# A change to a kernel

A Trainium2 kernel in Tile for eight cores. Each change is traced through the code before it is run; then its result is given, and at the end why.

## The inputs

From the reference program:

~~~python
kernel_name = 'mk_audio_tower_d1_tok_audfeat256_r4_b3420e'
~~~

The reference program's inputs, by name, type and shape, before any split over the cores:

~~~text
x: bfloat16 [64, 256, 128]
L0_tok_filt: bfloat16 [8, 128]
L0_tok_W_k: bfloat16 [1024, 64]
L0_tok_b_k: bfloat16 [64]
L0_attn_x_mix: bfloat16 [6, 64]
L0_attn_W_r: bfloat16 [64, 64]
L0_attn_W_k: bfloat16 [64, 64]
L0_attn_W_v: bfloat16 [64, 64]
L0_attn_W_o: bfloat16 [64, 64]
L0_attn_A_w: bfloat16 [64, 64]
L0_attn_B_w: bfloat16 [64, 64]
L0_attn_b_w: bfloat16 [64]
L0_attn_A_a: bfloat16 [64, 64]
L0_attn_B_a: bfloat16 [64, 64]
L0_attn_b_a: bfloat16 [64]
L0_attn_A_g: bfloat16 [64, 128]
L0_attn_B_g: bfloat16 [128, 64]
L0_attn_k_k: bfloat16 [64]
L0_attn_k_a: bfloat16 [64]
L0_attn_r_k: bfloat16 [64]
L0_attn_gn_w: bfloat16 [64]
L0_attn_gn_b: bfloat16 [64]
L0_ffn_gamma: bfloat16 [64]
L0_ffn_beta: bfloat16 [64]
L0_ffn_Wr: bfloat16 [64, 8]
L0_ffn_br: bfloat16 [8]
L0_ffn_W1: bfloat16 [8, 64, 128]
L0_ffn_b1: bfloat16 [8, 128]
L0_ffn_W2: bfloat16 [8, 128, 64]
L0_ffn_b2: bfloat16 [8, 64]
~~~

## The kernel

This version passes the check below.

~~~python
import numpy as np
import ml_dtypes
import concourse.bass as bass
from concourse import mybir
F32 = mybir.dt.float32
F16 = mybir.dt.float16
BF16 = mybir.dt.bfloat16
I32 = mybir.dt.int32
U16 = mybir.dt.uint16
ACT = mybir.ActivationFunctionType
OP = mybir.AluOpType
DECAY_SCALE = -0.6065306597126334
KSH = 56.0 * float(np.log(2.0))
NLEV = 7
def _bc(ap, dim, n):
    shape = list(ap.shape)
    shape[dim] = n
    return ap.broadcast_to(shape)
def input_shard_spec():
    return {"x": (("core_a", "core_b", "hbm"), None, None)}
def _consts():
    i = np.arange(128)
    ident = np.eye(128)
    half = (i[:, None] // 64) == (i[None, :] // 64)
    cblk = np.eye(128) - half / 64.0
    tri = (i[:, None] <= i[None, :]) * 1.0
    avg2 = np.zeros((128, 2))
    avg2[:64, 0] = 1 / 64.0
    avg2[64:, 1] = 1 / 64.0
    ones = np.full((128, 128), 1 / 128.0)
    blk = half * 1.0
    c64 = np.eye(64) - 1 / 64.0
    cdup = np.tile(c64, (2, 2))
    idup = np.tile(np.eye(64), (2, 2))
    d8 = (i[:, None] // 8 == np.arange(8)[None, :]) * 1.0
    pack = np.concatenate([ident, cblk, tri, ones, blk, cdup, idup, avg2, d8], axis=1).astype(np.float16)
    strict = (i[:, None] < i[None, :]) * 1
    incl = (i[:, None] <= i[None, :]) * 1
    maskA = np.concatenate([strict, incl, strict, incl], axis=1).astype(np.uint16)
    lev = []
    for n in range(NLEV):
        s = 1 << n
        j = np.array([c for c in range(128) if (c // s) % 2 == 0])
        m = ((i[:, None] // (2 * s)) == (j[None, :] // (2 * s))) & ((i[:, None] // s) % 2 == 1)
        lev.append(m.astype(np.uint16))
    masks = np.concatenate([maskA] + lev, axis=1)
    return pack, masks
def kernel(tc, ins, outs):
    nc = tc.nc
    out = outs[0]
    pack, masks = _consts()
    c_pack = nc.inline_tensor(pack, name="cpack")
    c_id = nc.inline_tensor(np.eye(128).astype(ml_dtypes.bfloat16), name="cid")
    c_mask = nc.inline_tensor(masks, name="cmask")
    c_fill = nc.inline_tensor(np.tile(np.eye(128), (1, 8)).astype(np.float16), name="cfill")
    A = lambda n: ins["L0_attn_" + n]
    Fn = lambda n: ins["L0_ffn_" + n]
    x = ins["x"]
    SHARE = {"he0": ("big", 2), "he1": ("big", 2)}
    for a, b in (("og", "t1"), ("amt", "sgt"), ("r16", "tw"), ("sqo", "sqk"), ("sqh", "sqk"), ("h2s", "asb"), ("yg", "tw"), ("repa", "rep"),
                 ("repo", "rep"), ("reph", "rep"), ("gt6", "gt"), ("gt7", "gt"), ("svb", "gt"), ("sq", "sqk"), ("repk", "sgt")):
        SHARE[a] = (b, 1)
    for e in range(8):
        for hh in range(2):
            SHARE[f"zs{hh}{e}"] = ("zs", 5)
    ZP = ((2, 0, 2, 0), (0, 0, 0, 2))
    with tc.sbuf_pool(name="const", bufs=1) as cp, tc.sbuf_pool(name="work", bufs=1) as work, tc.psum_pool(
        name="ps0", bufs=3
    ) as pp0, tc.psum_pool(name="ps1", bufs=3) as pp1, tc.psum_pool(name="ps2", bufs=2) as pp2:
        pools = [pp0, pp1, pp2]
        def psq(q, shape, dt=F32):
            return pools[q].tile(shape, dt, name=f"ps{q}", tag=f"ps{q}")
        def ctile(shape, dt, name):
            return cp.tile(shape, dt, name=name)
        xtok = [ctile([128, 2, 4, 128], BF16, f"xtok{q}") for q in range(2)]
        def xload(q, eng):
            for hh in range(2):
                eng.dma_start(
                    out=xtok[q][:, hh], in_=x[4 * hh + 2 * q : 4 * hh + 2 * q + 2, :, :].flatten().rearrange("(p f) -> p f", p=128)
                )
        identb = ctile([128, 128], BF16, "identb")
        wk = ctile([128, 8, 64], BF16, "wk")
        filt = ctile([8, 128], BF16, "filt")
        cpk = ctile([128, pack.shape[1]], F16, "cpk")
        NBIG = 7
        ident, cblk, tri, ones128, blkc, cdup, idup = (cpk[:, 128 * k : 128 * k + 128] for k in range(NBIG))
        avg2f = cpk[:, 128 * NBIG : 128 * NBIG + 2]
        d8 = cpk[0:64, 128 * NBIG + 2 : 128 * NBIG + 10]
        wall = ctile([64, 8, 64], BF16, "wall")
        aat = ctile([64, 64], BF16, "aat")
        ba = ctile([64, 64], BF16, "ba")
        bsrc = ctile([64, 5, 64], BF16, "bsrc")
        mk = ctile([128, 512 + 64 * NLEV], U16, "mk")
        xload(0, nc.sync)
        nc.scalar.dma_start(out=identb[:], in_=c_id[:, :])
        nc.scalar.dma_start(out=filt[:], in_=ins["L0_tok_filt"][:, :])
        nc.scalar.dma_start(out=wk[:], in_=ins["L0_tok_W_k"][:, :].rearrange("(f d) k -> d f k", f=8))
        xload(1, nc.sync)
        nc.sync.dma_start(out=cpk[:], in_=c_pack[:, :])
        nc.sync.dma_start(out=aat[:], in_=A("A_a")[:, :])
        nc.sync.dma_start(out=ba[:], in_=A("B_a")[:, :])
        nc.sync.dma_start(out=wall[:, 1], in_=A("A_w")[:, :])
        nc.sync.dma_start(out=wall[:, 2], in_=A("W_k")[:, :])
        nc.sync.dma_start(out=wall[:, 0], in_=A("W_r")[:, :])
        nc.sync.dma_start(out=wall[:, 3], in_=A("W_v")[:, :])
        nc.sync.dma_start(out=bsrc[:, 0], in_=A("B_w")[:, :])
        nc.sync.dma_start(out=mk[:], in_=c_mask[:, :])
        nc.sync.dma_start(out=wall[:, 6:8], in_=A("A_g")[:, :].rearrange("k (g m) -> k g m", g=2))
        nc.sync.dma_start(out=bsrc[:, 1:3], in_=A("B_g")[:, :].rearrange("(g k) m -> k g m", g=2))
        nc.sync.dma_start(out=bsrc[:, 3], in_=A("W_o")[:, :])
        NA = 9
        vrowa = ctile([NA, 128], BF16, "vrowa")
        vb = lambda ap: _bc(ap.unsqueeze(1), 1, 2)
        mix = A("x_mix")
        nc.gpsimd.dma_start(out=vrowa[0:5, :], in_=vb(mix[0:5, :]))
        nc.gpsimd.dma_start(out=vrowa[5:6, :], in_=vb(mix[3:4, :]))
        nc.gpsimd.dma_start(out=vrowa[6:8, :], in_=vb(_bc(mix[5:6, :], 0, 2)))
        nc.gpsimd.dma_start(out=vrowa[8:9, :], in_=vb(ins["L0_tok_b_k"][:].unsqueeze(0)))
        VN = [A("b_a"), A("k_k"), A("k_a"), A("r_k"), A("gn_w"), A("gn_b"), Fn("gamma"), Fn("beta")]
        NV = len(VN)
        vrow = ctile([NV, 128], BF16, "vrow")
        for k, v in enumerate(VN):
            nc.gpsimd.dma_start(out=vrow[k : k + 1, :], in_=vb(v[:].unsqueeze(0)))
        V_BA, V_KK, V_KA, V_RK, V_GW, V_GB, V_GAM, V_BET = range(NV)
        bwrow = ctile([128, 128], BF16, "bwrow")
        nc.gpsimd.dma_start(out=bwrow[:], in_=_bc(_bc(A("b_w")[:].unsqueeze(0).unsqueeze(1), 0, 128), 1, 2))
        w1 = ctile([128, 8, 128], BF16, "w1")
        w2 = ctile([128, 8, 64], BF16, "w2")
        b1r = ctile([8, 128], BF16, "b1r")
        w1bd = ctile([128, 2, 8, 128], F16, "w1bd")
        wr = ctile([128, 8], BF16, "wr")
        brb = ctile([128, 8], BF16, "brb")
        b2r = ctile([64, 64], BF16, "b2r")
        xT = [ctile([128, 2, 520], BF16, f"xT{q}") for q in range(2)]
        Asb = [work.tile([128, 4, 8, 128], F16, name=f"Asb{q}", tag=f"big_{q}", bufs=2) for q in range(2)]
        Esb = [[[ctile([128, 4, 128], F16, f"Esb{q}{hh}_{n}") for n in range(NLEV)] for hh in range(2)] for q in range(2)]
        XX = [[ctile([128, 1152], F16, f"XX{q}{hh}") for hh in range(2)] for q in range(2)]
        S0 = [ctile([128, 2, 128], BF16, f"S0{q}") for q in range(2)]
        E2 = [ctile([128, 4, 130], BF16, f"E2{q}") for q in range(2)]
        hs = [ctile([128, 2, 258], F16, f"hs{q}") for q in range(2)]
        hcp = [ctile([128, 512], F16, f"hcp{q}") for q in range(2)]
        xnb = [ctile([128, 512], F16, f"xn{q}") for q in range(2)]
        ygs_ = [ctile([128, 512], F16, f"ygs{q}") for q in range(2)]
        c2 = lambda t: t[:, 0:496].rearrange("p (a b) -> p a b", a=2)
        ysb = [[ctile([128, 4, 64], BF16, f"ysb{q}{hh}") for hh in range(2)] for q in range(2)]
        wbd = ctile([128, 2, 8, 128], F16, "wbd")
        bd = ctile([128, 5, 128], F16, "bd")
        kc = ctile([128, 2], F32, "kc")
        dum = work.tile([128, 512], F16, name="dum", tag="ygb_1", bufs=1)
        nc.vector.memset(dum[:], 0.0)
        nc.vector.memset(xT[0][:, :, 512:520], 0.0)
        nc.vector.memset(xT[1][:, :, 512:520], 0.0)
        nc.vector.memset(kc[:, 0:1], KSH)
        nc.vector.memset(kc[:, 1:2], -KSH)
        for q in range(2):
            nc.vector.memset(hs[q][:, :, 0:1], 0.0)
        act0 = ctile([128, 1], F32, "act0")
        nc.scalar.activation(act0[:], kc[:, 0:1], ACT.Tanh)
        nc.vector.memset(wbd[:], 0.0)
        nc.vector.memset(bd[:], 0.0)
        def fill(q, n):
            for hh in range(2):
                if n < 0:
                    nc.sync.dma_start(out=XX[q][hh][:, 0:1024], in_=c_fill[:, :])
                else:
                    nc.sync.dma_start(out=Esb[q][hh][n][:], in_=c_fill[:, 0:512].rearrange("p (k i) -> p k i", k=4))
        def warm(n):
            wp = psq(2, [128, 512])
            for _ in range(n):
                nc.tensor.matmul(wp[:], lhsT=dum[:, 0:128], rhs=dum[:], start=True, stop=True)
        filtT = ctile([128, 8], BF16, "filtT")
        wc = ctile([128, 8, 64], F16, "wc")
        def xtrans(q):
            tps = []
            for hh in range(2):
                tp = psq(q, [128, 4, 128], BF16)
                for j in range(4):
                    nc.tensor.transpose(tp[:, j], xtok[q][:, hh, j], identb[:])
                tps.append(tp)
            return tps
        def xcopy(q, tps, engs):
            for hh in range(2):
                dst = xT[q][:, hh, 0:512].rearrange("d (p j) -> d j p", j=4)
                (nc.vector.tensor_copy if engs[hh] == "v" else nc.scalar.copy)(dst, tps[hh][:])
        def wtq(q, shape, dt, name):
            tag, n = SHARE.get(name, (name, 1))
            return work.tile(shape, dt, name=f"{name}_{q}", tag=f"{tag}_{q}", bufs=n)
        reps = {}
        def rs_stats(q, sq, nm):
            st = psq(q, [128, 4, 2])
            for c in range(4):
                nc.tensor.matmul(st[:, c], lhsT=sq[:, 128 * c : 128 * c + 128], rhs=avg2f, start=True, stop=True)
            return st
        def rs_steps(q, st, scale, eps, op, nm, wide=False):
            xx = wtq(q, [128, 8], F32, "nx" + nm)
            yy = wtq(q, [128, 8], F32, "ny" + nm)
            tt = wtq(q, [128, 8], F32, "nt" + nm)
            uu = wtq(q, [128, 8], F32, "nu" + nm)
            rep = wtq(q, [128, 8], F32 if wide else F16, "rp" + nm)
            reps[q, nm] = rep
            V = nc.vector
            return [
                lambda: V.tensor_scalar(xx[:], st[:].rearrange("p a b -> p (a b)"), scale, eps, OP.mult, op),
                lambda: V.tensor_scalar(yy[:].bitcast(I32), xx[:].bitcast(I32), -0.5, 1597463007.0, OP.mult, OP.add),
                lambda: V.tensor_mul(tt[:], yy[:], yy[:]),
                lambda: V.tensor_mul(tt[:], tt[:], xx[:]),
                lambda: V.tensor_scalar(uu[:], tt[:], 0.375, -1.25, OP.mult, OP.add),
                lambda: V.tensor_mul(uu[:], uu[:], tt[:]),
                lambda: V.scalar_tensor_tensor(rep[:], uu[:], 1.875, yy[:], OP.add, OP.mult),
            ]
        def rs_bcast(q, nm, wide=False):
            rep = reps[q, nm]
            bc = psq(q, [128, 512])
            for c in range(4):
                for k in range(2):
                    nc.tensor.matmul(
                        bc[64 * k : 64 * k + 64, 128 * c : 128 * c + 128], lhsT=_bc(rep[:, 2 * c + k : 2 * c + k + 1], 1, 64),
                        rhs=ident32[:] if wide else ident, start=True, stop=True,
                    )
            return bc
        vec8 = ctile([128, NA], F32, "vec8")
        h_ = [work.tile([128, 512], F16, name=f"h_{q}", tag=f"h_{q}", bufs=1) for q in range(2)]
        aaT = ctile([64, 64], BF16, "aaT")
        vcab = ctile([64, 2, 64], F16, "vcab")
        rm = ctile([64, 2], F32, "rm")
        wm = ctile([64, 2, 8, 64], F16, "wm")
        vec = ctile([128, NV], F32, "vec")
        nkk = ctile([128, 4], F32, "nkk")
        col = lambda k: vec[:, k : k + 1]
        bsf = ctile([64, 4, 64], F16, "bsf")
        rkbd = ctile([128, 128], F16, "rkbd")
        ident32 = ctile([128, 128], F32, "ident32")
        def conv_mm(q, hp, lo, hi):
            for k in range(lo, hi):
                f, hh = divmod(k, 2)
                nc.tensor.matmul(
                    hp[64 * hh : 64 * hh + 64], lhsT=wc[:, f], rhs=xT[q][:, hh, f : f + 512],
                    start=(f == 0), stop=(f == 7),
                )
        def relu(q, hp):
            nc.scalar.activation(h_[q][:], hp[:], ACT.Relu, bias=vec8[:, 8:9])
            nc.gpsimd.tensor_copy(c2(hcp[q]), h_[q][:].rearrange("p (a b) -> p a b", a=2)[:, :, 0:248])
        def center(q):
            hc = psq(q, [128, 512])
            nc.tensor.matmul(hc[:], lhsT=cblk, rhs=h_[q][:], start=True, stop=True)
            sq = wtq(q, [128, 512], BF16, "sq")
            nc.scalar.activation(sq[:], hc[:], ACT.Square)
            return sq
        def hsmul(q, bc):
            nc.vector.tensor_tensor(
                out=hs[q][:, :, 1:257], in0=h_[q][:].rearrange("p (a b) -> p a b", a=2),
                in1=bc[:].rearrange("p (a b) -> p a b", a=2), op=OP.mult,
            )
        def wmul(lo, hi, src):
            nc.vector.tensor_tensor(
                out=wm[:, 1, lo:hi], in0=src, in1=_bc(vec8[0:64, lo:hi].unsqueeze(2), 2, 64), op=OP.mult
            )
            nc.vector.tensor_sub(wm[:, 0, lo:hi], src, wm[:, 1, lo:hi])
        def wprod(d, lo, hi):
            wps = psq(2, [128, hi - lo, 64])
            nc.tensor.matmul(
                wps[:].rearrange("p a b -> p (a b)"), lhsT=cdup[0:64],
                rhs=wm[:, d, lo:hi].rearrange("p a b -> p (a b)"), start=True, stop=True,
            )
            return wps
        def wstore(d, lo, hi, wps):
            nc.scalar.copy(wbd[0:64, d, lo:hi, 0:64], wps[0:64])
            nc.scalar.copy(wbd[64:128, d, lo:hi, 64:128], wps[64:128])
        P = [{}, {}]
        def proj_q(q, k, pq):
            pr = psq(pq, [128, 2, 256])
            nc.tensor.matmul(pr[:], lhsT=wbd[:, 0, k], rhs=hs[q][:, :, 1:257], start=True, stop=False)
            nc.tensor.matmul(pr[:], lhsT=wbd[:, 1, k], rhs=hs[q][:, :, 0:256], start=False, stop=True)
            return pr[:].rearrange("p a b -> p (a b)")
        def pairs_q(q, m, hh, pq):
            sl = slice(64 * hh, 64 * hh + 64)
            am = psq(pq, [128, 4, 128])
            src = P[q]["bt"] if m < 2 else P[q]["kt"]
            ar = P[q]["ar"]
            for c in range(2):
                for p in range(2):
                    cg = 2 * p + c
                    nc.tensor.matmul(
                        am[:, 2 * c + p], lhsT=src[sl, 128 * cg : 128 * cg + 128], rhs=ar[sl, cg, m % 2],
                        start=True, stop=True,
                    )
            msk = _bc(mk[:, 128 * m : 128 * m + 128].unsqueeze(1), 1, 4)
            if m % 2 == 0:
                nc.vector.copy_predicated(Asb[q][:, m, 4 * hh : 4 * hh + 4], msk, am[:])
                return
            amt = wtq(q, [128, 4, 128], F32, "amt")
            nc.scalar.copy(amt[:], am[:])
            nc.gpsimd.affine_select(
                out=Asb[q][:, m, 4 * hh : 4 * hh + 4], in_=amt[:], pattern=[[0, 4], [1, 128]], compare_op=OP.is_ge,
                fill=0.0, base=0, channel_multiplier=-1,
            )
        v4 = lambda t: t.rearrange("p (a b) -> p a b", a=4)
        def s_w(q):
            pw = proj_q(q, 1, q)
            tw = P[q]["tw"] = wtq(q, [128, 512], F16, "tw")
            nc.scalar.activation(tw[:], pw, ACT.Tanh)
        def s_k(q):
            pk = proj_q(q, 2, q)
            sqk = P[q]["sqk"] = wtq(q, [128, 512], BF16, "sqk")
            nc.scalar.activation(sqk[:], pk, ACT.Square, scale=col(V_KK))
            P[q]["pk"] = pk
        def s_ksb(q):
            ksb = P[q]["ksb"] = wtq(q, [128, 512], F16, "ksb")
            nc.scalar.copy(ksb[:], P[q]["pk"])
        def s_p2(q):
            tw = P[q]["tw"]
            p2 = psq(q, [128, 4, 128])
            for c in range(4):
                nc.tensor.matmul(p2[:, c], lhsT=tw[:, 128 * c : 128 * c + 128], rhs=bd[:, 0], start=True, stop=False)
                nc.tensor.matmul(p2[:, c], lhsT=ones128, rhs=bwrow[:], start=False, stop=True)
            sgt = P[q]["sgt"] = wtq(q, [128, 4, 128], F32, "sgt")
            nc.scalar.activation(sgt[:], p2[:], ACT.Tanh, scale=0.5)
        def s_sg(q):
            sg = P[q]["sg"] = wtq(q, [128, 4, 128], F16, "sg")
            nc.vector.tensor_scalar(sg[:], P[q]["sgt"][:], 0.5, 0.5, OP.mult, OP.add)
            cum = P[q]["cum"] = psq(q, [128, 4, 128])
            for c in range(4):
                nc.tensor.matmul(cum[:, c], lhsT=sg[:, c], rhs=tri, start=True, stop=True)
        def s_exp(q):
            cum = P[q]["cum"]
            E3 = P[q]["E3"] = wtq(q, [128, 512], BF16, "E3")
            nc.scalar.activation(
                E3[:], cum[:].rearrange("p a b -> p (a b)"), ACT.Exp, bias=kc[:, 1:2], scale=-DECAY_SCALE
            )
            nc.scalar.activation(E2[q][:, :, 1:129], cum[:], ACT.Exp, bias=kc[:, 0:1], scale=DECAY_SCALE)
        def s_a(q):
            pa = proj_q(q, 4, q)
            ath = wtq(q, [128, 512], F16, "ath")
            nc.scalar.activation(ath[:], pa, ACT.Tanh, bias=nkk[:, 3:4], scale=0.5)
            asb = P[q]["asb"] = wtq(q, [128, 512], F16, "asb")
            nc.gpsimd.tensor_scalar(asb[:], ath[:], -0.5, -0.5, OP.mult, OP.add)
            t1 = P[q]["t1"] = wtq(q, [128, 512], F16, "t1")
            nc.gpsimd.tensor_scalar(t1[:], ath[:], nkk[:, 2:3], nkk[:, 1:2], OP.mult, OP.add)
        def s_st(q):
            st = rs_stats(q, P[q]["sqk"], "k")
            P[q]["nk"] = rs_steps(q, st, 64.0, 1e-24, OP.max, "k", wide=True)
        def s_nk(q, lo, hi):
            for f in P[q]["nk"][lo:hi]:
                f()
        def s_bck(q):
            P[q]["bck"] = rs_bcast(q, "k", True)
        def s_kf(q):
            kf = P[q]["kf"] = wtq(q, [128, 512], F16, "kf")
            nc.vector.tensor_mul(kf[:], P[q]["ksb"][:], P[q]["t1"][:])
        def s_kkn(q):
            D = P[q]
            kkn = D["kkn"] = wtq(q, [128, 512], F16, "kkn")
            nc.vector.scalar_tensor_tensor(kkn[:], D["ksb"][:], nkk[:, 0:1], D["bck"][:], OP.mult, OP.mult)
            aab = wtq(q, [128, 512], F16, "aab")
            nc.vector.tensor_mul(aab[:], kkn[:], D["asb"][:])
            bt = D["bt"] = wtq(q, [128, 512], BF16, "bt")
            nc.vector.tensor_mul(bt[:], aab[:], D["E3"][:])
            ar = D["ar"] = wtq(q, [128, 4, 2, 128], BF16, "ar")
            nc.vector.tensor_mul(ar[:, :, 0], v4(kkn[:]), E2[q][:, :, 0:128])
        def s_kt(q):
            kt = P[q]["kt"] = wtq(q, [128, 512], BF16, "kt")
            nc.vector.tensor_mul(kt[:], P[q]["kf"][:], P[q]["E3"][:])
        def s_ar1(q):
            D = P[q]
            pr = proj_q(q, 0, 2)
            r16 = wtq(q, [128, 512], F16, "r16")
            nc.scalar.copy(r16[:], pr)
            nc.vector.tensor_mul(D["ar"][:, :, 1], v4(r16[:]), E2[q][:, :, 1:129])
            rk = D["rk"] = wtq(q, [128, 512], F16, "rk")
            nc.gpsimd.tensor_mul(rk[:], r16[:], D["kf"][:])
        for q in range(2):
            nc.gpsimd.memset(Asb[q][:, 0].bitcast(F32), 0.0)
            nc.gpsimd.memset(S0[q][:], 0.0)
            nc.gpsimd.memset(E2[q][:, :, 0:1], 2.0**56)
        ET = mybir.EngineType
        with tc.manual_schedule(engines={ET.PE, ET.Activation, ET.DVE}):
            warm(5)
            tp0 = xtrans(0)
            xcopy(0, tp0, "vs")
            warm(2)
            fps = psq(1, [128, 8], BF16)
            nc.tensor.transpose(fps[:], filt[:], identb[0:8, 0:8])
            nc.vector.tensor_copy(filtT[:], fps[:])
            nc.vector.tensor_tensor(out=wc[:], in0=wk[:], in1=_bc(filtT[:].unsqueeze(2), 2, 64), op=OP.mult)
            tp1 = xtrans(1)
            xcopy(1, tp1, "vs")
            hp0 = psq(0, [128, 512])
            conv_mm(0, hp0, 0, 16)
            vps8 = psq(2, [128, NA], BF16)
            nc.tensor.transpose(vps8[:], vrowa[:], identb[0:NA, 0:NA])
            nc.vector.tensor_copy(vec8[:], vps8[:])
            relu(0, hp0)
            hp1 = psq(1, [128, 512])
            conv_mm(1, hp1, 0, 2)
            aps = psq(2, [64, 64], BF16)
            nc.tensor.transpose(aps[:], aat[:], identb[0:64, 0:64])
            nc.vector.tensor_copy(aaT[:], aps[:])
            conv_mm(1, hp1, 2, 6)
            abps = psq(2, [64, 64])
            nc.tensor.matmul(abps[:], lhsT=aaT[:], rhs=ba[:], start=True, stop=True)
            nc.vector.tensor_copy(vcab[:, 1], abps[:])
            sq0 = center(0)
            wmul(0, 4, wall[:, 0:4])
            conv_mm(1, hp1, 6, 10)
            st0 = rs_stats(0, sq0, "a")
            stp = rs_steps(0, st0, 1.0, 1e-5, OP.add, "a")
            wmul(4, 5, vcab[:, 1:2])
            w0 = wprod(0, 0, 5)
            w1_ = wprod(1, 0, 5)
            for f in stp:
                f()
            conv_mm(1, hp1, 10, 16)
            wstore(0, 0, 5, w0)
            bc0 = rs_bcast(0, "a")
            hsmul(0, bc0)
            wstore(1, 0, 5, w1_)
            relu(1, hp1)
            bps_ = psq(2, [128, 64])
            nc.tensor.matmul(bps_[:], lhsT=idup[0:64], rhs=bsrc[:, 0], start=True, stop=True)
            nc.vector.tensor_copy(bd[0:64, 0, 0:64], bps_[0:64])
            nc.vector.tensor_copy(bd[64:128, 0, 64:128], bps_[64:128])
            vps = psq(2, [128, NV], BF16)
            nc.tensor.transpose(vps[:], vrow[:], identb[0:NV, 0:NV])
            nc.vector.tensor_copy(vec[:], vps[:])
            nc.vector.tensor_scalar(nkk[:, 0:1], col(V_KK), -1.0, None, OP.mult)
            nc.vector.tensor_scalar(nkk[:, 1:2], col(V_KA), -0.5, 1.0, OP.mult, OP.add)
            nc.vector.tensor_scalar(nkk[:, 2:3], col(V_KA), 0.5, None, OP.mult)
            nc.vector.tensor_scalar(nkk[:, 3:4], col(V_BA), 0.5, None, OP.mult)
            s_w(0)
            nc.vector.tensor_copy(ident32[:], ident)
            sq1 = center(1)
            s_k(0)
            s_p2(0)
            st1 = rs_stats(1, sq1, "a")
            stp1 = rs_steps(1, st1, 1.0, 1e-5, OP.add, "a")
            s_ksb(0)
            s_st(0)
            s_a(0)
            for f in stp1[0:3]:
                f()
            s_nk(0, 0, 1)
            stp1[3]()
            s_nk(0, 1, 2)
            stp1[4]()
            s_nk(0, 2, 3)
            stp1[5]()
            s_nk(0, 3, 4)
            stp1[6]()
            bc1 = rs_bcast(1, "a")
            s_nk(0, 4, 5)
            s_sg(0)
            s_nk(0, 5, 7)
            s_exp(0)
            hsmul(1, bc1)
            nc.vector.reduce_sum(rm[:, 0:1], wall[:, 3], axis=mybir.AxisListType.X)
            nc.vector.tensor_scalar(rm[:, 0:1], rm[:, 0:1], -1.0 / 64, None, OP.mult)
            nc.vector.tensor_scalar(vcab[:, 0], wall[:, 3], rm[:, 0:1], None, OP.add)
            wmul(5, 6, vcab[:, 0:1])
            wmul(6, 8, wall[:, 6:8])
            s_w(1)
            s_bck(0)
            s_k(1)
            s_kf(0)
            s_kkn(0)
            s_p2(1)
            s_st(1)
            pairs_q(0, 0, 0, 0)
            s_nk(1, 0, 1)
            pairs_q(0, 0, 1, 0)
            s_a(1)
            s_nk(1, 1, 2)
            s_sg(1)
            w0 = wprod(0, 5, 8)
            w1_ = wprod(1, 5, 8)
            s_nk(1, 2, 5)
            s_exp(1)
            s_ksb(1)
            s_nk(1, 5, 7)
            s_bck(1)
            wstore(0, 5, 8, w0)
            wstore(1, 5, 8, w1_)
            s_kf(1)
            s_kkn(1)
            pairs_q(1, 0, 0, 1)
            pairs_q(1, 0, 1, 1)
        nc.gpsimd.tensor_scalar(rkbd[:], blkc, col(V_RK), 0.0, OP.mult, OP.add)
        def gprep():
            nc.vector.reduce_sum(rm[:, 1:2], bsrc[:, 3], axis=mybir.AxisListType.X)
            nc.vector.tensor_scalar(rm[:, 1:2], rm[:, 1:2], -1.0 / 64, None, OP.mult)
            nc.vector.tensor_copy(bsf[:, 0:3], bsrc[:, 1:4])
            nc.vector.tensor_scalar(bsf[:, 3], bsrc[:, 3], rm[:, 1:2], None, OP.add)
            bps4 = psq(2, [128, 4, 64])
            nc.tensor.matmul(
                bps4[:].rearrange("p a b -> p (a b)"), lhsT=idup[0:64], rhs=bsf[:].rearrange("p a b -> p (a b)"),
                start=True, stop=True,
            )
            nc.vector.tensor_copy(bd[0:64, 1:5, 0:64], bps4[0:64])
            nc.scalar.copy(bd[64:128, 1:5, 64:128], bps4[64:128])
        for n in range(-1, NLEV):
            for q in range(2):
                fill(q, n)
        for q in range(2):
            for m in (2,):
                nc.gpsimd.memset(Asb[q][:, m].bitcast(F32), 0.0)
        for hh in range(2):
            sl = slice(64 * hh, 64 * hh + 64)
            nc.gpsimd.dma_start(out=w1[sl], in_=Fn("W1")[:, :, :].rearrange("e d h -> d e h"))
            nc.gpsimd.dma_start(out=wr[sl], in_=Fn("Wr")[:, :])
            nc.gpsimd.memset(w1bd[64 - 64 * hh : 128 - 64 * hh, hh], 0.0)
        nc.gpsimd.dma_start(out=w2[:], in_=Fn("W2")[:, :, :].rearrange("e h d -> h e d"))
        nc.gpsimd.dma_start(out=b1r[:], in_=Fn("b1")[:, :])
        nc.gpsimd.dma_start(out=brb[:], in_=_bc(Fn("br")[:].unsqueeze(0), 0, 128))
        nc.gpsimd.dma_start(out=b2r[:], in_=_bc(Fn("b2")[:, :].unsqueeze(0), 0, 8))
        for q in range(2):
            for t in (hcp[q], xnb[q], ygs_[q]):
                nc.gpsimd.memset(t[:, 496:512], 0.0)
        ffn = []
        def ffn_prep():
            for hh in range(2):
                sl = slice(64 * hh, 64 * hh + 64)
                nc.gpsimd.tensor_scalar(w1bd[sl, hh], w1[sl], vec[sl, V_GAM : V_GAM + 1], 0.0, OP.mult, OP.add)
            betb = ctile([128, 1], BF16, "betb")
            nc.vector.tensor_copy(betb[:], col(V_BET))
            bps = psq(2, [128, 8])
            for e in range(8):
                nc.tensor.matmul(bps[:, e : e + 1], lhsT=w1[0:64, e], rhs=betb[0:64], start=True, stop=True)
            b1ps = psq(2, [128, 8], BF16)
            nc.tensor.transpose(b1ps[:], b1r[:], identb[0:8, 0:8])
            b1s = ctile([128, 8], F32, "b1s")
            nc.vector.tensor_copy(b1s[:], b1ps[:])
            b1c = ctile([128, 8], F32, "b1c")
            nc.vector.tensor_tensor(out=b1c[:], in0=bps[:], in1=b1s[:], op=OP.add)
            betf = ctile([64, 128], BF16, "betf")
            nc.vector.tensor_copy(betf[:], _bc(betb[0:64], 1, 128))
            rps = psq(2, [128, 8])
            nc.tensor.matmul(rps[:], lhsT=betf[:], rhs=wr[0:64], start=True, stop=True)
            brc = ctile([128, 8], F32, "brc")
            nc.vector.tensor_tensor(out=brc[:], in0=rps[:], in1=brb[:], op=OP.add)
            wrbd = ctile([128, 2, 8], F16, "wrbd")
            nc.gpsimd.memset(wrbd[:], 0.0)
            for hh in range(2):
                sl = slice(64 * hh, 64 * hh + 64)
                nc.gpsimd.tensor_scalar(wrbd[sl, hh], wr[sl], vec[sl, V_GAM : V_GAM + 1], 0.0, OP.mult, OP.add)
            b2p = ctile([64, 8, 64], F16, "b2p")
            nc.gpsimd.tensor_tensor(
                out=b2p[:], in0=_bc(b2r[:].unsqueeze(1), 1, 8), in1=_bc(d8.unsqueeze(2), 2, 64), op=OP.mult
            )
            ffn.append((b1c, brc, wrbd, b2p))
        def pewarm(dst, src, n):
            for _ in range(n):
                nc.tensor.matmul(dst, lhsT=ident, rhs=src, start=True, stop=True)
        WOG, WYG, WHS = (2, 2), (3, 0), (3, 0)
        def stream(q):
            def ps(shape, dt=F32):
                return psq(q, shape, dt)
            def wt(shape, dt, name):
                tag, n = SHARE.get(name, (name, 1))
                return work.tile(shape, dt, name=f"{name}_{q}", tag=f"{tag}_{q}", bufs=n)
            def rsqrt_bc(sq, scale, eps, op, nm, wide=False):
                f = rs_stats(q, sq, nm)
                for step in rs_steps(q, f, scale, eps, op, nm, wide):
                    step()
                return rs_bcast(q, nm, wide)
            h = h_[q]
            proj = lambda k, pq=q: proj_q(q, k, pq)
            ksb, kf, bt, kt, ar, pr = (P[q].get(n) for n in ("ksb", "kf", "bt", "kt", "ar", "pr"))
            def pairs(m, hh, pq):
                pairs_q(q, m, hh, pq)
            side = sidework(q, proj, pairs)
            aux = {}
            def level(n, hh):
                s = 1 << n
                X = XX[q][hh]
                hv = lambda t, two: t.rearrange("p (a two s) -> p a two s", two=2, s=s)[:, :, two]
                pe = ps([128, 256])
                xh = hv(X[:, 0:512], 0)
                ns = 64 // s
                for b in range(4):
                    nc.tensor.matmul(
                        pe[:, 64 * b : 64 * b + 64], lhsT=Asb[q][:, 0, 4 * hh + b], rhs=xh[:, ns * b : ns * b + ns],
                        start=True, stop=True,
                    )
                E = Esb[q][hh][n][:].rearrange("p k i -> p (k i)")
                msk = _bc(mk[:, 512 + 64 * n : 576 + 64 * n].unsqueeze(1), 1, 4)
                eh = hv(E, 0)
                e4 = Esb[q][hh][n][:].rearrange("p k (a two s) -> p k a two s", two=2, s=s)[:, :, :, 0]
                nc.vector.copy_predicated(
                    e4, msk.rearrange("p k (a s) -> p k a s", s=s), pe[:].rearrange("p (k a s) -> p k a s", k=4, s=s)
                )
                last = n == NLEV - 1
                pxt = ps([128, 2, 256])
                xth = hv(X[:, 512:1024], 1)
                if not last:
                    for b in range(4):
                        nc.tensor.matmul(
                            pxt[:, 0, 64 * b : 64 * b + 64], lhsT=X[:, 512 + 128 * b : 640 + 128 * b],
                            rhs=eh[:, ns * b : ns * b + ns], start=True, stop=True,
                        )
                for b in range(4):
                    nc.tensor.matmul(
                        pxt[:, 1, 64 * b : 64 * b + 64], lhsT=E[:, 128 * b : 128 * b + 128],
                        rhs=xth[:, ns * b : ns * b + ns], start=True, stop=True,
                    )
                if last:
                    nc.scalar.copy(xth, pxt[:, 1].rearrange("p (a s) -> p a s", s=s))
                else:
                    w = X[:, 0 : 2 * (512 + s)].rearrange("p (w z) -> p w z", w=2)[:, :, 0:512]
                    w = w.rearrange("p w (a two s) -> p w a two s", two=2, s=s)[:, :, :, 0]
                    nc.scalar.copy(w, pxt[:].rearrange("p w (a s) -> p w a s", s=s))
            for n in range(NLEV):
                for hh in range(2):
                    level(n, hh)
                for _ in range(2):
                    aux.update(next(side, {}))
                yield
            for d in side:
                aux.update(d)
            Vt, ygb, ggw = aux["Vt"], aux["ygb"], aux["ggw"]
            bk, rsb0 = aux["bk"], aux["rsb0"]
            op_ = ps([128, 4, 128])
            for c in range(2):
                if c == 1:
                    rp = ps([128, 4, 64])
                    for p in range(2):
                        nc.tensor.matmul(
                            rp[:, 2 * p : 2 * p + 2].rearrange("p a b -> p (a b)"), lhsT=ar[:, 2 * p + c, 0], rhs=S0[q][:, p],
                            start=True, stop=True,
                        )
                        for hh in range(2):
                            nc.tensor.matmul(
                                rp[:, 2 * p + hh], lhsT=Asb[q][:, 2, 4 * hh + 2 * c + p],
                                rhs=Vt[:, 2 * p + c, 64 * hh : 64 * hh + 64], start=False, stop=True, skip_group_check=True,
                            )
                    rsb = wt([128, 4, 64], F16, "rsb1")
                    (nc.vector.tensor_copy if q else nc.scalar.copy)(rsb[:], rp[:])
                else:
                    rsb = rsb0
                up = ps([128, 4, 64])
                for p in range(2):
                    for hh in range(2):
                        b = hh * 4 + c * 2 + p
                        nc.tensor.matmul(up[:, 2 * p + hh], lhsT=XX[q][hh][:, 512 + 128 * (b % 4) : 640 + 128 * (b % 4)], rhs=rsb[:, 2 * p + hh], start=True, stop=True)
                un = wt([128, 4, 64], F16, f"un{c}")
                (nc.vector.tensor_copy if q else nc.scalar.copy)(un[:], up[:])
                if c == 0:
                    sp = ps([128, 2, 64])
                    for p in range(2):
                        for hh in range(2):
                            sl = slice(64 * hh, 64 * hh + 64)
                            nc.tensor.matmul(sp[sl, p], lhsT=bk[:, 2 * p, sl], rhs=un[:, 2 * p + hh], start=True, stop=False)
                            nc.tensor.matmul(sp[sl, p], lhsT=bk[:, 2 * p + 1, sl], rhs=Vt[:, 2 * p, sl], start=False, stop=True)
                    for hh in range(2):
                        sl = slice(64 * hh, 64 * hh + 64)
                        e2l = _bc(E2[q][sl].rearrange("k (p c) t -> k p c t", c=2)[:, :, 0, 128:129], 2, 64)
                        nc.vector.scalar_tensor_tensor(S0[q][sl, :, sl], sp[sl], 2.0**-56, e2l, OP.mult, OP.mult)
                for p in range(2):
                    cg = 2 * p + c
                    for hh in range(2):
                        b = hh * 4 + c * 2 + p
                        sl = slice(64 * hh, 64 * hh + 64)
                        nc.tensor.matmul(op_[sl, cg], lhsT=un[:, 2 * p + hh], rhs=Asb[q][:, 1, b], start=True, stop=False)
                        nc.tensor.matmul(op_[sl, cg], lhsT=Vt[:, cg, sl], rhs=Asb[q][:, 3, b], start=False, stop=True)
                    if c == 1:
                        nc.tensor.matmul(
                            op_[:, cg], lhsT=S0[q][:, p], rhs=ar[:, cg, 1], start=False, stop=True, skip_group_check=True
                        )
                yield
            opf = op_[:].rearrange("p a b -> p (a b)")
            sqo = wt([128, 512], BF16, "sqo")
            nc.scalar.activation(sqo[:], opf, ACT.Square)
            og = wt([128, 512], F16, "og")
            nc.vector.tensor_mul(og[:], opf, ggw[:])
            st_o = rs_stats(q, sqo, "o")
            pewarm(opf, og[:], WOG[q])
            for step in rs_steps(q, st_o, 1.0, 64e-5, OP.add, "o"):
                step()
            bco = rs_bcast(q, "o")
            yg = wt([128, 512], F16, "yg")
            nc.vector.tensor_mul(yg[:], og[:], bco[:])
            v2 = lambda t: t.rearrange("p (a b) -> p a b", a=2)[:, :, 0:248]
            nc.gpsimd.tensor_add(c2(ygs_[q]), v2(yg[:]), v2(ygb[:]))
            yield
            h2 = ps([128, 512])
            nc.tensor.matmul(h2[:], lhsT=cblk, rhs=h[:], start=True, stop=False)
            nc.tensor.matmul(h2[:], lhsT=bd[:, 4], rhs=ygb[:], start=False, stop=False)
            nc.tensor.matmul(h2[:], lhsT=bd[:, 4], rhs=yg[:], start=False, stop=True)
            pewarm(bco[:], yg[:], WYG[q])
            sqh = wt([128, 512], BF16, "sqh")
            nc.scalar.activation(sqh[:], h2[:], ACT.Square)
            h2s = wt([128, 512], F16, "h2s")
            nc.scalar.copy(h2s[:], h2[:])
            st_h = rs_stats(q, sqh, "h")
            pewarm(bco[:], h2s[:], WHS[q])
            for step in rs_steps(q, st_h, 256.0 * (1.0 + 1e-5), 256e-10, OP.add, "h"):
                step()
            bch = rs_bcast(q, "h")
            nc.vector.scalar_tensor_tensor(c2(xnb[q]), v2(h2s[:]), 16.0, v2(bch[:]), OP.mult, OP.mult)
            yield
            b1c, brc, wrbd, b2p = ffn[0]
            xnf, hcf, ygf = xnb[q][:], hcp[q][:], ygs_[q][:]
            def tok(ap, j):
                return ap.rearrange("k (t j) -> k t j", j=4)[:, :, j]
            NT = 128
            heb = {}
            ypb = {}
            def z1(hh, es):
                if hh not in heb:
                    heb[hh] = wt([128, 8, 512], BF16, f"he{hh}")
                sl = slice(64 * hh, 64 * hh + 64)
                for e in es:
                    zp = ps([128, 512])
                    nc.tensor.matmul(zp[:], lhsT=w1bd[:, hh, e], rhs=xnf, start=True, stop=True)
                    nc.scalar.activation(heb[hh][:, e], zp[:], ACT.Gelu, bias=b1c[:, e : e + 1])
            z1(0, (0, 1))
            lp = ps([NT, 8, 8])
            for hh in range(2):
                for j in range(4):
                    nc.tensor.matmul(lp[:, 4 * hh + j], lhsT=tok(xnf, j), rhs=wrbd[:, hh], start=True, stop=True)
            lg = wt([NT, 8, 8], F32, "lg")
            nc.vector.tensor_tensor(out=lg[:], in0=lp[:], in1=_bc(brc[0:NT].unsqueeze(1), 1, 8), op=OP.add)
            top = wt([NT, 8, 8], F32, "top")
            for k in range(8):
                nc.vector.max(top[:, k], lg[:, k])
            z1(0, (2, 3))
            dlt = wt([NT, 8], F32, "dlt")
            nc.vector.tensor_sub(dlt[:], top[:, :, 1], top[:, :, 0])
            th = wt([NT, 8], F32, "th")
            nc.scalar.activation(th[:], dlt[:], ACT.Tanh, scale=0.5)
            yield
            ww2 = wt([NT, 8], F32, "ww2")
            nc.vector.tensor_scalar(ww2[:], th[:], 0.5, 0.5, OP.mult, OP.add)
            g1 = wt([NT, 8, 8], F32, "g1")
            g2 = wt([NT, 8, 8], F32, "g2")
            wf = wt([NT, 8, 8], F32, "wf")
            wf16 = wt([NT, 8, 8], F16, "wf16")
            b8 = lambda ap: _bc(ap, 2, 8)
            nc.vector.tensor_tensor(out=g1[:], in0=lg[:], in1=b8(top[:, :, 0:1]), op=OP.is_ge)
            nc.vector.tensor_tensor(out=g2[:], in0=lg[:], in1=b8(top[:, :, 1:2]), op=OP.is_ge)
            nc.vector.tensor_tensor(out=g1[:], in0=g1[:], in1=b8(th[:].unsqueeze(2)), op=OP.mult)
            nc.vector.tensor_tensor(out=g1[:], in0=b8(ww2[:].unsqueeze(2)), in1=g1[:], op=OP.subtract)
            nc.vector.tensor_tensor(out=wf[:], in0=g1[:], in1=g2[:], op=OP.mult)
            nc.gpsimd.tensor_copy(wf16[:], wf[:])
            z1(0, (4, 5))
            yield
            z1(0, (6, 7))
            yield
            wtp = ps([64, NT], F16)
            nc.tensor.transpose(wtp[:], wf16[:].rearrange("p a b -> p (a b)"), ident[0:NT, 0:NT])
            wT = wt([64, NT], F16, "wT")
            nc.vector.tensor_copy(wT[:], wtp[:])
            ytb = {}
            def yinit(hh):
                yt = ytb[hh] = psq(2, [NT, 4, 64])
                sl = slice(64 * hh, 64 * hh + 64)
                nc.tensor.matmul(
                    yt[:].rearrange("p a b -> p (a b)"), lhsT=wT[:],
                    rhs=b2p[:, 4 * hh : 4 * hh + 4].rearrange("p a b -> p (a b)"), start=True, stop=True,
                )
                for j in range(4):
                    for lhsT, rhs in ((tok(hcf, j), ident[:, sl]), (tok(ygf, j), bd[:, 3, sl])):
                        nc.tensor.matmul(yt[:, j], lhsT=lhsT, rhs=rhs, start=False, stop=True, skip_group_check=True)
            def z2(hh, e):
                zz = psq(ZP[q][e % 4], [NT, 4, 64])
                for j in range(4):
                    nc.tensor.matmul(zz[:, j], lhsT=tok(heb[hh][:, e], j), rhs=w2[:, e], start=True, stop=True)
                zs = wt([NT, 4, 64], F16, f"zs{hh}{e}")
                nc.vector.tensor_tensor(
                    out=zs[:], in0=zz[:], in1=_bc(wf[:, 4 * hh : 4 * hh + 4, e : e + 1], 2, 64), op=OP.mult
                )
                nc.tensor.matmul(
                    ytb[hh][:].rearrange("p a b -> p (a b)"), lhsT=ident[0:NT, 0:NT],
                    rhs=zs[:].rearrange("p a b -> p (a b)"), start=False, stop=True, skip_group_check=True,
                )
            z1(1, (0, 1, 2))
            yinit(0)
            for e in range(8):
                z2(0, e)
                if e % 2:
                    z1(1, (3 + e // 2,))
            nc.vector.tensor_copy(ysb[q][0][0:NT], ytb[0][:])
            z1(1, (7,))
            yield
            yinit(1)
            for e in range(8):
                z2(1, e)
            nc.vector.tensor_copy(ysb[q][1][0:NT], ytb[1][:])
            yield
        def sidework(q, proj_, pairs):
            def ps(shape, dt=F32):
                return psq(2, shape, dt)
            def wt(shape, dt, name):
                tag, n = SHARE.get(name, (name, 1))
                return work.tile(shape, dt, name=f"{name}_{q}", tag=f"{tag}_{q}", bufs=n)
            def proj(k):
                return proj_(k, 2)
            s_kt(q)
            bt, kt = P[q]["bt"], P[q]["kt"]
            pvt = ps([128, 4, 128])
            for c in range(4):
                p, cc = divmod(c, 2)
                o = 128 * cc
                nc.tensor.matmul(pvt[:, c], lhsT=hs[q][:, p, 1 + o : 129 + o], rhs=wbd[:, 0, 5], start=True, stop=False)
                nc.tensor.matmul(pvt[:, c], lhsT=hs[q][:, p, o : 128 + o], rhs=wbd[:, 1, 5], start=False, stop=True)
            Vt = wt([128, 4, 128], F16, "Vt")
            nc.scalar.copy(Vt[:], pvt[:])
            yield {"Vt": Vt}
            pairs(2, 0, 2)
            yield {}
            pairs(2, 1, 2)
            yield {}
            tb = ps([128, 4, 128], BF16)
            for p in range(2):
                o = 256 * p
                nc.tensor.transpose(tb[:, 2 * p], bt[:, o : o + 128], identb[:])
                nc.tensor.transpose(tb[:, 2 * p + 1], kt[:, o : o + 128], identb[:])
            bk = wt([128, 4, 128], BF16, "bk")
            nc.scalar.copy(bk[:], tb[:])
            yield {"bk": bk}
            rp = ps([128, 4, 64])
            for p in range(2):
                for hh in range(2):
                    nc.tensor.matmul(
                        rp[:, 2 * p + hh], lhsT=Asb[q][:, 2, 4 * hh + p], rhs=Vt[:, 2 * p, 64 * hh : 64 * hh + 64],
                        start=True, stop=True,
                    )
            rsb = wt([128, 4, 64], F16, "rsb0")
            nc.scalar.copy(rsb[:], rp[:])
            s_ar1(q)
            rk = P[q]["rk"]
            yield {"rsb0": rsb}
            pairs(1, 0, 2)
            yield {}
            pairs(1, 1, 2)
            yield {}
            pairs(3, 0, 2)
            yield {}
            pairs(3, 1, 2)
            yield {}
            gl = []
            for k in (6, 7):
                pg = proj(k)
                gt = wt([128, 512], F16, f"gt{k}")
                nc.scalar.activation(gt[:], pg, ACT.Tanh, scale=0.5)
                gs = wt([128, 512], F16, f"gs{k}")
                nc.gpsimd.tensor_scalar(gs[:], gt[:], 0.5, 0.5, OP.mult, OP.add)
                gl.append(gs)
                yield {}
            gp = ps([128, 512])
            nc.tensor.matmul(gp[:], lhsT=bd[:, 1], rhs=gl[0][:], start=True, stop=False)
            nc.tensor.matmul(gp[:], lhsT=bd[:, 2], rhs=gl[1][:], start=False, stop=True)
            gsb = wt([128, 512], F16, "gsb")
            nc.scalar.copy(gsb[:], gp[:])
            ggw = wt([128, 512], F16, "ggw")
            nc.gpsimd.tensor_scalar(ggw[:], gsb[:], col(V_GW), 0.0, OP.mult, OP.add)
            yield {"ggw": ggw}
            pv = proj(3)
            vsb = wt([128, 512], F16, "vsb")
            nc.scalar.copy(vsb[:], pv)
            yield {}
            sps = ps([128, 512])
            nc.tensor.matmul(sps[:], lhsT=rkbd[:], rhs=rk[:], start=True, stop=True)
            sv = wt([128, 512], F16, "sv")
            nc.vector.tensor_mul(sv[:], sps[:], vsb[:])
            svb = wt([128, 512], F16, "svb")
            nc.gpsimd.tensor_scalar(svb[:], sv[:], 1.0, col(V_GB), OP.mult, OP.add)
            ygb = wt([128, 512], F16, "ygb")
            nc.gpsimd.tensor_mul(ygb[:], svb[:], gsb[:])
            yield {"ygb": ygb}
        live = [stream(0), stream(1)]
        def run(q, n):
            for _ in range(n):
                if next(live[q], None) is not None:
                    pass
        run(0,2)
        gprep()
        run(1,1)
        run(0,1)
        run(1,1)
        run(0,1)
        ffn_prep()
        run(1,1)
        run(0,1)
        run(1,1)
        run(0,1)
        run(1,1)
        run(0,1)
        run(1,1)
        run(0,4)
        run(1,5)
        run(0,100)
        run(1,100)
        every = [[ctile([128, 8, 256], BF16, f"every{q}{hh}") for hh in range(2)] for q in range(2)]
        ov = out[:, :, :].rearrange("(r g s) t c -> g r (s t c)", r=8, g=4).rearrange("g r (p f) -> g p r f", p=124)
        order = [(0, 0), (0, 1), (1, 0), (1, 1)]
        with tc.collective(
            replica_groups=[list(range(8))], shared_outs=[every[q][hh][:] for q, hh in order], sems=4
        ) as cc:
            for k, (q, hh) in enumerate(order):
                cc.remote_dma_broadcast_einops(
                    every[q][hh][:], ysb[q][hh][:].rearrange("p j c -> p (j c)"), remote_sem=cc.sems[k],
                    repeat="R p f -> S p R f",
                )
            for k, (q, hh) in enumerate(order):
                cc.wait_inc(cc.sems[k], 16, acquire=[every[q][hh][:]])
        for k, (q, hh) in enumerate(order):
            eng = (nc.sync, nc.scalar)[k % 2]
            eng.dma_start(out=ov[2 * hh + q], in_=every[q][hh][0:124])
~~~

## The check

Each version is built for the chip and then run in the instruction-level simulator with its race detector on. The run must end, and the outputs must be finite and agree with the reference within bounds. A version can fail by a data race, a semaphore race, a deadlock, NaN or inf, wrong values, a read of memory that it has not written, or a refusal by the build. The simulator fills memory that was never written with NaN and refuses most reads of bytes that still belong to an earlier tile. Tile gives a tile its slot at its first write; tiles of one tag take their slots in the order in which the code first writes them, while other ready work may be reordered; a deadlock over slots is found when the kernel is built.

## Change 1, to the kernel above

~~~diff
--- before.py
+++ after.py
@@ -549,7 +549,7 @@
         def pewarm(dst, src, n):
             for _ in range(n):
                 nc.tensor.matmul(dst, lhsT=ident, rhs=src, start=True, stop=True)
-        WOG, WYG, WHS = (2, 2), (3, 0), (3, 0)
+        WOG, WYG, WHS = (2, 2), (3, 0), (3, 4)
         def stream(q):
             def ps(shape, dt=F32):
                 return psq(q, shape, dt)
@@ -711,6 +711,22 @@
                     zp = ps([128, 512])
                     nc.tensor.matmul(zp[:], lhsT=w1bd[:, hh, e], rhs=xnf, start=True, stop=True)
                     nc.scalar.activation(heb[hh][:, e], zp[:], ACT.Gelu, bias=b1c[:, e : e + 1])
+            ytb = {}
+            def yinit(hh):
+                yt = ytb[hh] = psq(2, [NT, 4, 64])
+                sl = slice(64 * hh, 64 * hh + 64)
+                nc.tensor.matmul(
+                    yt[:].rearrange("p a b -> p (a b)"), lhsT=w1bd[64:128, 0, 0], rhs=hcf[64:128, 0:256], start=True, stop=True
+                )
+                for j in range(4):
+                    for lhsT, rhs in ((tok(hcf, j), ident[:, sl]), (tok(ygf, j), bd[:, 3, sl])):
+                        nc.tensor.matmul(yt[:, j], lhsT=lhsT, rhs=rhs, start=False, stop=True, skip_group_check=True)
+            def ybias(hh):
+                nc.tensor.matmul(
+                    ytb[hh][:].rearrange("p a b -> p (a b)"), lhsT=wT[:],
+                    rhs=b2p[:, 4 * hh : 4 * hh + 4].rearrange("p a b -> p (a b)"), start=False, stop=True,
+                    skip_group_check=True,
+                )
             z1(0, (0, 1))
             lp = ps([NT, 8, 8])
             for hh in range(2):
@@ -722,6 +738,7 @@
             for k in range(8):
                 nc.vector.max(top[:, k], lg[:, k])
             z1(0, (2, 3))
+            yinit(0)
             dlt = wt([NT, 8], F32, "dlt")
             nc.vector.tensor_sub(dlt[:], top[:, :, 1], top[:, :, 0])
             th = wt([NT, 8], F32, "th")
@@ -748,17 +765,6 @@
             nc.tensor.transpose(wtp[:], wf16[:].rearrange("p a b -> p (a b)"), ident[0:NT, 0:NT])
             wT = wt([64, NT], F16, "wT")
             nc.vector.tensor_copy(wT[:], wtp[:])
-            ytb = {}
-            def yinit(hh):
-                yt = ytb[hh] = psq(2, [NT, 4, 64])
-                sl = slice(64 * hh, 64 * hh + 64)
-                nc.tensor.matmul(
-                    yt[:].rearrange("p a b -> p (a b)"), lhsT=wT[:],
-                    rhs=b2p[:, 4 * hh : 4 * hh + 4].rearrange("p a b -> p (a b)"), start=True, stop=True,
-                )
-                for j in range(4):
-                    for lhsT, rhs in ((tok(hcf, j), ident[:, sl]), (tok(ygf, j), bd[:, 3, sl])):
-                        nc.tensor.matmul(yt[:, j], lhsT=lhsT, rhs=rhs, start=False, stop=True, skip_group_check=True)
             def z2(hh, e):
                 zz = psq(ZP[q][e % 4], [NT, 4, 64])
                 for j in range(4):
@@ -772,15 +778,17 @@
                     rhs=zs[:].rearrange("p a b -> p (a b)"), start=False, stop=True, skip_group_check=True,
                 )
             z1(1, (0, 1, 2))
-            yinit(0)
             for e in range(8):
                 z2(0, e)
+                if e == 3:
+                    ybias(0)
                 if e % 2:
                     z1(1, (3 + e // 2,))
             nc.vector.tensor_copy(ysb[q][0][0:NT], ytb[0][:])
             z1(1, (7,))
             yield
             yinit(1)
+            ybias(1)
             for e in range(8):
                 z2(1, e)
             nc.vector.tensor_copy(ysb[q][1][0:NT], ytb[1][:])
~~~

### Trace

1. Hunks in order.
 - `WOG, WYG, WHS`: `WHS[1]` goes from 0 to 4, so stream 1 issues four extra `pewarm(bco[:], h2s[:], ...)` matmuls into a `ps1` tile.
 - New `ytb`, `yinit`, `ybias` after `z1`. The opening matmul of `yinit` now has `lhsT=w1bd[64:128, 0, 0]`, `rhs=hcf[64:128, 0:256]`, start=True. The bias product moves to `ybias` with start=False.
 - `yinit(0)` is called after `z1(0, (2, 3))`, so a `ps2` tile (pool of 2) is taken earlier.
 - The old definitions are removed.
 - `ybias(0)` runs after `z2(0, 3)`; `ybias(1)` follows `yinit(1)`.

2. Extra warm matmuls. In stream 1 the `ps1` tiles (3 slots) are written in the order `op_`, `st_o`, `bco`, `h2`, `st_h`, `bch`. With three slots, `h2` takes the slot of `op_`, `st_h` that of `st_o`, and `bch` that of `bco`. Does `pewarm` write `bco` after its slot has passed on? `pewarm(bco[:], h2s[:], WHS[q])` stands after `rs_stats(q, sqh, "h")` and before `bch = rs_bcast(q, "h")`, so `bco` is still the owner. Does it overwrite `bco` before `nc.vector.tensor_mul(yg[:], og[:], bco[:])` reads it? The tile dependency orders that write after the read, and nothing reads `bco` later. The operand `h2s` is filled by `nc.scalar.copy(h2s[:], h2[:])` just above: F16, [128,512], moving size 512, one bank. Stream 0 has the same shape with count 3. No other stream uses pool 1 here, since `ZP` holds only 0 and 2.

3. Names. `yinit` uses `NT`, `hcf`, `ygf`, `tok`, `w1bd` and `bd`; the stream's own names are set before the function definition (`xnf, hcf, ygf = ...`, `NT = 128`). `ybias` uses `wT`, a local of the generator assigned at `wT = wt([64, NT], F16, "wT")`. The first call comes in the loop below `z1(1, (0, 1, 2))`, after that assignment and after `nc.vector.tensor_copy(wT[:], wtp[:])`. `b2p` comes from `ffn[0]`, and `ffn_prep()` ran when stream 0 had done 4 segments. All names are bound.

4. Is the opening product really zero? `w1bd` is [128,2,8,128]. The memset is `w1bd[64 - 64 * hh : 128 - 64 * hh, hh]`; for hh=0 that is partitions 64..127 of block 0, for all eight experts. The later write `w1bd[sl, hh]` with hh=0 covers partitions 0..63 only; hh=1 writes block 1. So `w1bd[64:128, 0, 0]` is [64,128] of written zeros. The product is zero provided `hcf[64:128, 0:256]` is finite.

5. Is that slice written? `nc.gpsimd.tensor_copy(c2(hcp[q]), ...)` in `relu` fills columns 0..495 on all 128 partitions from a Relu result; the memset fills 496..511. Columns 0..255 are therefore finite F16. Zero times finite gives 0, with no NaN route.

6. Operand legality. Both inputs start at partition 64 with K=64, both F16, M=128, N=256, output [128,256] F32, which is 1 KiB of one bank. `pairs_q` uses the same start and K for hh=1. The product is legal.

7. Accumulation bits. By the Trainium skill's PSUM page, a `first_mm` matmul clears the bank's bits in the quadrants it writes, overwrites, and sets the bits of its columns. The opener writes all 256 columns on 128 partitions, so all four j blocks have bits set and hold 0. Trip j=0 adds `tok(hcf, 0)` by `ident[:, sl]`, then `tok(ygf, 0)` by `bd[:, 3, sl]`, each [128,64] out; j=3 does the same for columns 192..255. `z2` adds 256 columns each with start=False, and `ybias` adds its product. Does another start=True hit that bank before the copy? A live tile keeps its bank to itself (`ps2` tiles are padded to a bank), so no. The sum holds the same terms as before in another order, in F32.

8. Row tiles. The PSUM page warns that writes from different row tiles into one bank may collide. The opener occupies rows 64..127; its eight successors have K=128 and share those rows, so they cannot run in disjoint strips beside it. `ybias` uses rows 0..63 (`wT` has 64 partitions); the writes to that bank before it are K=128 (`zs` through `ident[0:NT, 0:NT]`, or the j loop for hh=1), and the same goes for those after. The opener and `ybias` on rows 64..127 and 0..63 would be the dangerous pair, but eight full-height products lie between them in `yinit(1)`, and the TensorE page says matmuls start and complete in program order.

9. Slots of `ps2`. Which code lies between the new and the old place of `yinit(0)`? Counting segments: before the tail, stream 0 has 2+1+1+1+1+1=7, then `run(0,4)` gives 11; stream 1 has 6, then `run(1,5)` gives 11. `sidework` is drained in segment 8 of each, so all its `ps2` tiles precede. `run(0,100)` then issues stream 0's segments 12 to 16 whole, and `run(1,100)` stream 1's. Apart from `yinit(0)` itself, segments 12 to 14, and segment 15 up to the old place, use only `ps(...)`, that is pool q. So the order of first writes in tag `ps2` is unchanged.

10. Walk for stream 0: yt0 holds one slot; zz for e=0,2,4,6 (`ZP[0]`) take the other in turn, each freed by the `zs` multiply. yt0 is freed by `tensor_copy(ysb[q][0][0:NT], ytb[0][:])`. yt1 follows, then zz e=0,2,4,6 again. Stream 1's yt0 takes a slot only after stream 0's last `ps2` zz has been first written. Could early hold by stream 1 starve stream 0? After that zz stream 0 asks for no `ps2` tile, and its e=7 uses pool 0. Stream 1's zz e=3 and e=7 (`ZP[1]`) use the slot yt1 of stream 0 frees. No cycle appears.

11. Does yt0 wait on something that itself needs yt0? Its writers need `hcp`, `ygs_`, `bd`, `w1bd`, all produced earlier. `ybias(0)` needs `wT`, whose source `wtp` is in pool q with three slots, while `zp`, `lp` and `wtp` are each consumed by ScalarE or VectorE. `ybias(0)` precedes `z2(0, 4)` in code and the copy to `ysb` comes after all, so the copy includes the bias; for hh=1 `ybias(1)` precedes the loop. The bias is added exactly once per half.

12. Weighing. The riskiest new access is the zero opener: its zeros close at the memset of `w1bd[64:128, 0]`, its finite moving data at the copy in `relu`. The longer hold of `ps2` closes by the segment count. The row-tile order leaves slight doubt. The forecast is a pass.

Verdict before the run: it passes the check (chance of passing: 91 in 100).

### Result

The version failed with a data race.

~~~text
concourse.bass_interp.WorkerRaceCondition: Worker process crashed during simulation: 1 (exit code 1), 2 (exit code 1), 3 (exit code 1), 4 (exit code 1), 5 (exit code 1), 6 (exit code 1), 7 (exit code 1), 8 (exit code 1)
Worker 1 raised bass_rust.PsumBankConflict: PSUM bank conflict (core 0): PE WRITE(ps2_1787) and the earlier PE WRITE(ps2_1787) both use PSUM bank 6, partitions 0-31, and nothing orders them: the earlier instruction is PE instruction #1652 and engine PE is only synchronized with PE instructions through #1642. PSUM collision: two Tensor Engine matmuls from different row tiles (stationary operands at SBUF partitions 64 and 0, tiling mode 64x128) write the same PSUM bank quadrant (partitions 0-127 and 0-127) without ordering. The PE array runs different row tiles of one tiling mode concurrently; o [cut]
Prior Instruction I-1788 :  PE Matmult out=[dt.float32@ps2_1787_set:[[256, 128], [1, 256]]] in=[dt.float16@hcp0_204_set+32768:[[512, 64], [1, 256]], dt.float16@w1bd_158_set+131072:[[2048, 64], [1, 128]]] start_tensor_calc=True stop_tensor_calc=True tile_size=(64, 128) tile_position=(64, 0) ldweights=False  layer=timed_kernel
Current Instruction I-1797 :  PE Matmult out=[dt.float32@ps2_1787_set:[[256, 128], [1, 256]]] in=[dt.float16@b2p_1000_set+256:[[512, 64], [1, 256]], dt.float16@wT_0_1694_set:[[128, 64], [1, 128]]] start_tensor_calc=False stop_tensor_calc=True tile_size=(64, 128) tile_position=(0, 0) ldweights=False  layer=timed_kernel
Prior Instruction Traceback:
File "kernel.py", line 898, in kernel
run(0,100)
File "kernel.py", line 880, in run
if next(live[q], None) is not None:
File "kernel.py", line 790, in stream
yinit(1)
File "kernel.py", line 718, in yinit
nc.tensor.m
~~~

## Trying a fix

Step 8 of the trace names this pair and wrongly clears it. I-1788 is the opener of `yinit(1)`: `lhsT=w1bd[64:128, 0, 0]`, mode 64x128, row tile 64. I-1797 is `ybias(1)`: `wT` with `b2p` from column 256 on, row tile 0. Both write ps2_1787 in bank 6. The eight products of the j loop are I-1789 to I-1796, but they supply no wait: PE is synchronized only through #1642 and the opener is #1652. Queue order does not separate two row tiles of one mode. The message is cut after "concurrently; o". The change set this off by moving the opening product to partitions 64..127. A repair must put opener and bias on one row tile. The bias is bound to partitions 0..63 by `wT`, so the opener has to move. `w1bd[0:64, 1]` is zero there, and one line serves both halves and both streams.

~~~diff
--- before.py
+++ after.py
@@ -717,5 +717,5 @@
                 sl = slice(64 * hh, 64 * hh + 64)
                 nc.tensor.matmul(
-                    yt[:].rearrange("p a b -> p (a b)"), lhsT=w1bd[64:128, 0, 0], rhs=hcf[64:128, 0:256], start=True, stop=True
+                    yt[:].rearrange("p a b -> p (a b)"), lhsT=w1bd[0:64, 1, 0], rhs=hcf[0:64, 0:256], start=True, stop=True
                 )
                 for j in range(4):
~~~

Opener and bias now both use row tile 0 in mode 64x128. For hh=1 the memset zeroes partitions 0..63 of block 1, and the gamma write touches only 64..127. Columns 0..255 of `hcf` are finite, so the product stays zero. Tiles, slots and instruction counts are unchanged. The remaining risk is a 64-row bias product behind 128-row writes, or another fault after the stop; the first kernel already mixes both heights in this bank, which makes a pass likely. Chance of passing: 90 in 100.

The patched version passed the check.

The run confirms that moving the opener to row tile 0 removes the conflict and that the 64-row bias product behind 128-row writes passes; the patched version was not run on a chip. The patch cures the fault and gives up no part of the change. "A repair must put opener and bias on one row tile" is too strong: a wait through another engine's result between the two would also order them.

## Why change 1 failed

The rule that decides is the PSUM page's: different row tiles may not write one bank at the same time, and software has to synchronize them. Queue order within TensorE is not enough.

Before change 1 the only K=64 write to the `yt` tile was the `wT` product, so no second row tile of that mode touched it.

Chip harm is unclear. The PSUM page measured error 1004 for such writes, but the TensorE page says matmuls start and end in program order, and eight full-height ones intervene.

The trace in hindsight. Step 8 went wrong. It assumed that queue order between two TensorE writes suffices, although the PSUM page makes different row tiles the exception.

The code shows `yinit(1)` followed at once by `ybias(1)`, with no `zs` between. For hh=0 the case differs: `ybias(0)` comes after `z2(0, 3)`, whose `zs` multiplies wait on PE results issued after the opener and feed PE again, which likely orders that pair. Step 8 told the halves apart by the writes just before `ybias`, but did not ask whether a wait lay between the opener and `ybias`.

Step 2 also listed the `ps1` tiles as `op_`, `st_o`, `bco`, leaving out `rp` and `up` of c=1, so its slot assignments are unproved. Its conclusion on `bco` holds, and the patched version passes with that part unchanged.

To carry over. When a change adds a matmul that fills only part of the array's rows (K=64 here) to a PSUM tile, compare its row tile with that of every other write of the same tiling mode to the same bank and quadrant. If they differ, put both on one row tile, give each its own PSUM tile, or require a wait (for instance through another engine's result) or an explicit drain between them. Intervening matmuls are no such wait.
